# A change to a kernel

A Trainium2 kernel in raw Bass. Each change is traced through the code before it is run; then its result is given, and at the end why.

## The inputs

From the reference program:

~~~python
kernel_name = 'mk_decoder_postln_d4_seqx_r8_480f0d'
~~~

The reference program's inputs, by name, type and shape:

~~~text
x: float32 [8, 256, 256]
ctx_2048: float32 [8, 64, 256]
mask_BxS2_bk0: bool [8, 64]
L0_attn_W_qkv: float32 [768, 256]
L0_attn_b_qkv: float32 [768]
L0_attn_W_out: float32 [256, 256]
L0_attn_b_out: float32 [256]
L0_xattn_Wq: float32 [256, 256]
L0_xattn_bq: float32 [256]
L0_xattn_Wkv: float32 [256, 512]
L0_xattn_bkv: float32 [512]
L0_xattn_Wp: float32 [256, 256]
L0_xattn_bp: float32 [256]
L0_ffn_w1: float32 [704, 256]
L0_ffn_w2: float32 [704, 256]
L0_ffn_w3: float32 [256, 704]
L1_attn_w_qkv: float32 [5120, 256]
L1_attn_w_o: float32 [256, 2048]
L1_attn_q_norm_w: float32 [128]
L1_attn_q_norm_b: float32 [128]
L1_attn_k_norm_w: float32 [128]
L1_attn_k_norm_b: float32 [128]
L1_xattn_wq: float32 [256, 256]
L1_xattn_bq: float32 [256]
L1_xattn_wkv: float32 [512, 256]
L1_xattn_bkv: float32 [512]
L1_xattn_wp: float32 [256, 256]
L1_xattn_bp: float32 [256]
L1_ffn_w1: float32 [1024, 256]
L1_ffn_g1: float32 [256]
L1_ffn_w2: float32 [1024, 256]
L1_ffn_g2: float32 [256]
L1_ffn_w3: float32 [256, 1024]
L1_ffn_g3: float32 [1024]
L2_attn_Wq: float32 [256, 256]
L2_attn_Wk: float32 [256, 256]
L2_attn_Wv: float32 [256, 256]
L2_attn_Wo: float32 [256, 256]
L2_attn_rms_w: float32 [256]
L2_xattn_Wq: float32 [256, 256]
L2_xattn_Wg: float32 [256, 256]
L2_xattn_bg: float32 [256]
L2_xattn_Wkv: float32 [512, 256]
L2_xattn_Wo: float32 [256, 256]
L2_ffn_gate_w: float32 [1024, 256]
L2_ffn_gate_b: float32 [1024]
L2_ffn_val_w: float32 [1024, 256]
L2_ffn_val_b: float32 [1024]
L2_ffn_out_w: float32 [256, 1024]
L2_ffn_out_b: float32 [256]
L3_attn_Wq: float32 [256, 4096]
L3_attn_Wk: float32 [256, 512]
L3_attn_Wv: float32 [256, 512]
L3_attn_Wo: float32 [4096, 256]
L3_attn_q_norm_w: float32 [128]
L3_attn_k_norm_w: float32 [128]
L3_ffn_w_gate: float32 [1024, 256]
L3_ffn_w_up: float32 [1024, 256]
L3_ffn_w_down: float32 [256, 1024]
~~~

## The kernel

This version passes the check below. Parts that the changes do not touch are left out, as marked.

~~~python
from contextlib import ExitStack
import numpy as np
import concourse.bass as bass
from concourse import mybir
P = 128
SEQS = 8
TOK = 256
TT = TOK // P
DM = 256
KC = DM // P
CTX = 64
HEADS = 16
DH = DM // HEADS
PAD = 32
PCH = HEADS * PAD // P
WIDE = 128
# ... lines 17 to 29 left out
AX = mybir.AxisListType
BLOBS = [
# ... lines 32 to 54 left out
    return sum(columns(s) for _, s in entries)
class Views(dict):
    def __init__(self, tile, entries):
        at = 0
# ... lines 59 to 69 left out
        self.eng, self.own, self.count = eng, own, {}
    def __call__(self, ins, sem=None, free=False):
        sem = self.own if sem is None else sem
# ... lines 73 to 76 left out
class Core:
# ... lines 78 to 82 left out
        self.X = self.sb("X", [P, (SEQS + 2) * TT, DM])
# ... lines 84 to 96 left out
        self.On = self.sb("On", [P, TT, DM])
# ... lines 98 to 102 left out
        self.ps = ctx.enter_context(nc.psum_tensor("ps", [P, 8, 512], F32))
        self.loaded = [ctx.enter_context(nc.semaphore(f"loaded_{name}")) for name, _ in BLOBS]
    def sb(self, name, shape, dt=F32):
        return self.ctx.enter_context(self.nc.sbuf_tensor("s_" + name, shape, dt))
    def bank(self, n, dt=F32):
        b = self.ps[:, n, :]
        return b if dt is F32 else b.bitcast(dt)
class Sublayer:
    def __init__(self, core, n):
        self.core, self.nc = core, core.nc
# ... lines 113 to 125 left out
    def sb(self, name, shape, dt=F32):
        return self.ctx.enter_context(self.nc.sbuf_tensor(f"{self.tag}_{name}", shape, dt))
    def sem(self, *names):
        new = [self.ctx.enter_context(self.nc.semaphore(f"{self.tag}_{name}")) for name in names]
        self.sems += new
        return new
    def clear(self):
        with self.nc.Block() as block:
            @block.gpsimd
            def _(pool):
                numbers = sorted(s.num for s in self.sems)
                first = numbers[0]
                for n, after in zip(numbers, numbers[1:] + [None]):
                    if after != n + 1:
                        pool.sem_clear(range(first, n + 1))
                        first = after
# ... lines 142 to 144 left out
    def pe_turn_x(self, pe, bank=0, t=0):
# ... lines 146 to 152 left out
    def act_xT(self, a, bank=0, t=0):
# ... lines 154 to 167 left out
    def pe_project_on(self, pe, w, bank=1, t=0, tiles=range(TT)):
# ... lines 169 to 179 left out
    def vec_norm(self, v, i, bank, bias=None, apart=False):
# ... lines 181 to 203 left out
    def vec_norm_scale(self, v, at, t=0):
# ... lines 205 to 210 left out
    def vec_add_y(self, v, at, bank, bias, t=0):
# ... lines 212 to 219 left out
            def _(pe):
                self.pe_turn_on(pe)
                self.pe_project_on(pe, w)
            @block.scalar
            def _(a):
                self.act_oT(a)
            @block.vector
            def _(eng):
                v = Counted(eng, self.vec_step)
                self.vec_add_y(v, SEQS, 1, bias)
                self.vec_norm_of(v, SEQS)
            @block.gpsimd
            def _(g):
                self.pool_rstd(g)
# ... lines 234 to 237 left out
            def _(eng):
                self.vec_norm_of(Counted(eng, self.vec_step), SEQS)
            @block.gpsimd
            def _(g):
                self.pool_rstd(g)
# ... lines 243 to 247 left out
def over(ap, n):
    return ap.rearrange("p (o d) -> p o d", o=1).broadcast_to([ap.shape[0], n, ap.shape[1]])
def spread(ap, n):
    return ap.rearrange("p (h o) -> p h o", o=1).broadcast_to([ap.shape[0], ap.shape[1], n])
def project(pe, out, lhs, rhs, n=KC):
    for k in range(n):
        last = pe.matmul(out, lhs(k), rhs(k), start=(k == 0), stop=(k == n - 1))
    return last
def causal_scores(pe, c, bank, q, k, K=slice(0, P)):
# ... lines 257 to 260 left out
        last = pe.matmul(out[:, j * P:(j + 1) * P], c.idb[:], c.causal[:], start=False, stop=True)
# ... lines 262 to 269 left out
    U = SEQS * PAIRS
# ... lines 271 to 288 left out
        qT = S.sb("qT", [P, 2, 2, KC, TOK])
        kT = S.sb("kT", [P, 2, KC, TOK])
        V = S.sb("V", [P, 2, TT, HEADS * PAD])
        OT = S.sb("OT", [P, 2, 4, TOK])
        pr = S.sb("probs", [P, 4, 2, 3 * P])
# ... lines 294 to 301 left out
        halves = side.rearrange("p (j d) -> p j d", j=2)
# ... lines 303 to 366 left out
                    v(e.tensor_tensor(heads_of(V[:, i % 2, j, :])[:, :, 0:DH], heads_of(halves[:, j, :]), heads_of(w["bv"]), ALU.add),
                      side_vec if j == TT - 1 else None, free=True)
# ... lines 369 to 379 left out
            def _(sp):
                prefetch(sp)
# ... lines 382 to 497 left out
            def _(g):
                g.wait_ge(S.loaded, 16)
                for i in range(SEQS):
                    if i:
                        g.wait_ge(side_vec, vec_through(("Y", i - 1)))
                        S.pool_rstd(g, i - 1)
                    g.tensor_tensor(Xb[:], c.X[:, (i + 1) * TT:(i + 2) * TT, :], over(w["bo"], TT), ALU.add).then_inc(xb_ready, 1)
                S.pool_rstd(g, SEQS - 1)
# ... lines 506 to 510 left out
    v(e.tensor_reduce(am, heads_of(x), AX.X, ALU.max, apply_absolute_value=True))
# ... lines 512 to 515 left out
def sublayer_l0_cross(core, n, prefetch):
    nc, c = core.nc, core
    KEYS = SEQS * CTX
    KT = KEYS // P
    ROWS = 4 * DH
    QCH = HEADS * ROWS // P
    PAIRS = TT * HEADS // 2
    U = SEQS * PAIRS
# ... lines 524 to 545 left out
    with Sublayer(core, n) as S:
        w = S.w
        row = S.sb("row", [P, TT, DM])
        kx = c.oT
        tmp = S.sb("tmp", [P, TT, DM])
# ... lines 551 to 554 left out
        kT = S.sb("kT", [P, QCH, KEYS], BF16)
        qT = S.sb("qT", [P, 2, QCH, TOK], BF16)
# ... lines 557 to 562 left out
        sm = S.sb("sums", [P, 2, 2 * HEADS])
# ... lines 564 to 570 left out
        turned = S.sem("turned_0", "turned_1", "turned_2", "turned_3")
        ctxT = c.k["cT"].rearrange("p k b m -> p k (b m)")
        side = c.bank(7)
        halves = side.rearrange("p (j d) -> p j d", j=2)
# ... lines 575 to 635 left out
                v(e.tensor_tensor(row[:], halves, over(w["bq"], TT), ALU.add), side_vec)
# ... lines 637 to 663 left out
        with nc.Block() as block:
            @block.sync
            def _(sp):
                prefetch(sp)
                for p in range(U):
                    sp.wait_ge(exp_ready, p + 1)
                    if p >= 4:
                        sp.wait_ge(o_made, p - 3)
                    sp.dma_start_transpose(out=pT[:, p % 4].rearrange("p x (t q) -> p (x t) q", q=P), in_=flat(pf[:, p % 4])).then_inc(
                        turned[p % 4], 16)
# ... lines 674 to 731 left out
            def _(a):
                def exps(p):
# ... lines 734 to 737 left out
                    for x in range(2):
                        at = j * HEADS + 2 * m + x
# ... lines 740 to 762 left out
            def _(eng):
                v = Counted(eng, S.vec_step)
                def maxima(p):
# ... lines 766 to 768 left out
                    for x in range(2):
                        at = j * HEADS + 2 * m + x
# ... lines 771 to 787 left out
                    v(eng.tensor_tensor(x, c.bank(t)[:, 0:DM], w["bk"], ALU.add))
                    quantize_heads(v, x, am[:, 0:HEADS], ks[:, 0, :], inv[:, 0:HEADS], tmp[:, 0, :])
                    v(eng.tensor_tensor(heads_of(x), heads_of(tmp[:, 0, :]), spread(ks[:, 0, :], DH), ALU.mult), k_rows)
                for f in range(KC):
                    eng.wait_ge(vT_ready, f + 1)
                    a_, s_, i_ = (vsc[:, f, x:x + 1] for x in range(3))
# ... lines 794 to 887 left out
    NS = SEQS
# ... lines 889 to 899 left out
            def _(sp):
                prefetch(sp)
            @block.tensor
            def _(pe):
                mean_pe(pe)
            @block.scalar
            def _(a):
                mean_act(a)
                ternary_act(a)
            @block.vector
            def _(eng):
                v = Counted(eng, S.vec_step)
                mean_vec(v)
                v(eng.tensor_scalar(mean[:, 0:3], mean[:, 0:3], 1e-8, None, ALU.add))
                ternary_vec(v)
# ... lines 915 to 952 left out
            def _(a):
                S.act_xT(a)
                for s in range(NS):
                    for m in range(FCH):
                        g = FCH * s + m
                        a.wait_ge(gates_made, g + 1)
                        if g >= 2:
                            a.wait_ge(h_ready, g - 1)
                        a.activation(sg[0:rows[m], g % 2, :], c.bank(2 + g % 4)[0:rows[m], 0:TOK],
                                     ACT.Sigmoid).then_inc(sig_ready, 1)
                    if s + 1 < NS:
                        S.act_xT(a, t=s + 1)
# ... lines 965 to 999 left out
            def _(g):
                for t in range(NS):
                    S.pool_rstd(g, t)
        S.clear()
def sublayer_ternary_ffn(core, n, prefetch, kind):
# ... lines 1005 to 1014 left out
    with Sublayer(core, n) as S:
# ... lines 1016 to 1032 left out
        if norms:
            xs = S.sb("xs", [P, DM])
# ... lines 1035 to 1041 left out
        (sums_ready, sums_made, inv_ready, part_ready, w_ready, xi_ready, xi_turned, xiT_ready, gu_made, silu_ready, gu_used,
         hscale_ready, hround_ready, hiT_ready, y_tile, xscale_ready, xround_ready) = S.sem(
            "sums_ready", "sums_made", "inv_ready", "part_ready", "w_ready", "xi_ready", "xi_turned", "xiT_ready", "gu_made",
            "silu_ready", "gu_used", "hscale_ready", "hround_ready", "hiT_ready", "y_tile", "xscale_ready", "xround_ready")
        last_sums_ready, rows_done = S.sem("last_sums_ready", "rows_done")
        last_stage = kind == "L3F"
        if norms:
            ln_ready, xsum_ready, xmean_ready, xrr_ready, hsum_ready, hmean_ready, hrr_ready = S.sem(
                "ln_ready", "xsum_ready", "xmean_ready", "xrr_ready", "hsum_ready", "hmean_ready", "hrr_ready")
        if biases:
            pre_ready, = S.sem("pre_ready")
        if hadamard:
            u_ready, u_turned, uT_ready, had_made = S.sem("u_ready", "u_turned", "uT_ready", "had_made")
        hq_turned = S.sem("hq_turned_0", "hq_turned_1")
# ... lines 1056 to 1061 left out
        with nc.Block() as block:
# ... lines 1063 to 1142 left out
            def _(a):
                def square_input(t):
                    if t:
                        a.wait_ge(xsum_ready, t)
                    a.activation(xs[:], row(t), ACT.Square, accum_out=ss[:, t, 0:1]).then_inc(xsum_ready, 1)
                def silu(t, hf):
# ... lines 1149 to 1152 left out
                    else:
# ... lines 1154 to 1156 left out
                        a.activation(gt[:, g % 2, :], c.bank(1 + 2 * (g % 2)), ACT.Silu,
                                     scale=f[:, t, 0:1]).then_inc(silu_ready, 1)
# ... lines 1159 to 1166 left out
                def round_hidden(t):
# ... lines 1168 to 1174 left out
                    a.activation(hq[:, t % 2, :], x, ACT.Copy, scale=rq[:, t, 2:3]).then_inc(hround_ready, 1)
                def prepare(m):
                    a.wait_ge(inv_ready, 1)
                    if norms:
                        a.activation(parts[m], parts[m], ACT.Tanh, scale=inv[:, m:m + 1]).then_inc(part_ready, 1)
                    elif m == 1:
                        a.activation(parts[1], parts[1], ACT.Identity, bias=c.magic[:, 0:1], scale=inv[:, 1:2]).then_inc(part_ready, 1)
                    elif m == 2:
                        a.activation(parts[2], parts[2], ACT.Identity, bias=c.magic[:, 0:1], scale=inv[:, 2:3]).then_inc(part_ready, 1)
# ... lines 1184 to 1191 left out
                if norms:
                    a.wait_ge(inv_ready, 1)
                    a.activation(lnp[:, 0:3], mean[:, 0:3], ACT.Ln, bias=c.ones[:, 0:1]).then_inc(ln_ready, 1)
                    a.activation(lnm[:, 0:3], mean[:, 0:3], ACT.Ln, bias=c.ones[:, 0:1], scale=-1.0).then_inc(ln_ready, 1)
# ... lines 1196 to 1233 left out
            def _(eng):
# ... lines 1235 to 1352 left out
                def norm(t):
                    eng.wait_ge(S.rstd_ready, t + 1)
                    v(eng.tensor_scalar(row(t), c.R[:, t % 2, :], c.mv[:, t % 2, 0:1], c.rs[:, t % 2:t % 2 + 1],
                                        ALU.subtract, ALU.mult), rows_done)
                eng.wait_ge(S.loaded, 16)
                v(eng.tensor_reduce(tot[:, 0:1], parts[0], AX.X, ALU.add, apply_absolute_value=True), sums_ready, free=True)
# ... lines 1359 to 1370 left out
                if norms:
                    eng.wait_ge(ln_ready, 2)
                    v(eng.tensor_tensor(wsc[:, 0:3], lnp[:, 0:3], lnm[:, 0:3], ALU.subtract))
# ... lines 1374 to 1415 left out
        S.clear()
def sublayer_l1_cross(core, n, prefetch):
    nc, c = core.nc, core
# ... lines 1419 to 1424 stand in the diff
        w = S.w
        tmp = S.sb("tmp", [P, TT, DM])
        wqT = S.sb("wqT", [P, KC, DM])
        wpT = S.sb("wpT", [P, KC, DM])
# ... lines 1429 to 1438 stand in the diff
        xs, os_ = (S.sb(x, [P, 2, TT]) for x in ("xscale", "oscale"))
        xn, on = (S.sb(x, [P, TT, DM], I16) for x in ("xn", "on"))
        bqs = S.sb("bqs", [P, KC])
        Ob = S.sb("Ob", [P, TT, DM])
        Xb = c.Xc
        mx = S.sb("mx", [P, U, HC])
        ri = S.sb("ri", [P, PAIRS, 2])
        (w_ready, w_turned, w_taken, ctx_ready, kv_made, xq_ready, q_made, q_ready, kd_ready, vd_ready, scores_made, diff_ready,
         exp_ready, turned, turned_ready, o_made, o_read, x_scaled, x_rounded, o_scaled, o_rounded, xb_ready, bqs_ready) = S.sem(
# ... lines 1448 to 1453 stand in the diff
            v(e.tensor_scalar(sc[:], am[:], 1.0 / 127.0, 1e-8, ALU.mult, ALU.max))
            v(e.reciprocal(inv[:], sc[:]))
            for k in range(TT):
                v(e.tensor_scalar(tmp[:, k, :], x[:, k, :], inv[:, k:k + 1], MAGIC, ALU.mult, ALU.add), free=k == 0)
            for k in range(TT):
                v(e.tensor_scalar(out[:, k, :], tmp[:, k, :], MAGIC, sc[:, k:k + 1], ALU.subtract, ALU.mult), sem, free=k == 0)
        def row_scales(v, out, x, sem):
            e = v.eng
            v(e.tensor_reduce(am[:], x, AX.X, ALU.max, apply_absolute_value=True))
            v(e.tensor_scalar(out[:, 0, :], am[:], 1.0 / 127.0, 1e-8, ALU.mult, ALU.max))
            v(e.reciprocal(out[:, 1, :], out[:, 0, :]), sem, free=True)
        def act_quantize(a, out, x, whole, scales, rounded, first, ready):
            for k in range(TT):
                a.activation(whole[:, k, :], x[:, k, :], ACT.Copy, scale=scales[:, 1, k:k + 1]).then_inc(rounded, 1)
            for k in range(TT):
# ... lines 1469 to 1476 stand in the diff
            a.wait_ge(o_scaled, i + 1)
            if i:
                a.wait_ge(S.oT_made, i)
            act_quantize(a, c.On, Ob[:], on, os_, o_rounded, TT * i, S.on_ready)
        def pe_turn_xq(pe, t=0):
            pe.wait_ge(xq_ready, TT * (t + 1))
# ... lines 1483 to 1485 left out
            for k in range(KC):
                for j in range(TT):
                    last = pe.transpose(xt[:, k, j * P:(j + 1) * P], Xq[:, j, k * P:(k + 1) * P], c.k["ident"])
            last.then_inc(S.xT_made, 1)
        def pe_q(pe, t=0):
            pe.wait_ge(S.xT_ready, t + 1)
            for ch in range(KC):
                last = project(pe, c.bank(0)[:, ch * TOK:(ch + 1) * TOK], lambda k: wqT[:, k, ch * P:(ch + 1) * P],
                               lambda k: c.XT[:, k, :])
            last.then_inc(q_made, 1)
        def act_q(a, b, t=0):
            a.wait_ge(q_made, t + 1)
            for ch in range(KC):
                a.activation(qT[:, b, ch, :], c.bank(0)[:, ch * TOK:(ch + 1) * TOK], ACT.Identity, bias=bqs[:, ch:ch + 1],
# ... lines 1500 to 1506 stand in the diff
        with nc.Block() as block:
            @block.sync
            def _(sp):
                prefetch(sp)
            @block.vector
# ... lines 1512 to 1539 stand in the diff
                for ch in range(KC):
# ... lines 1541 to 1552 stand in the diff
                        pe.wait_ge(w_taken, t - 1)
# ... lines 1554 to 1600 stand in the diff
                    pe.wait_ge(turned_ready, u + 1)
                    if b and u % U == 0:
                        pe.wait_ge(vd_ready, b)
# ... lines 1604 to 1615 left out
                    if i:
                        pe.wait_ge(S.y_read, i)
                    S.pe_project_on(pe, wpT, 7, i)
# ... lines 1619 to 1626 stand in the diff
                        values(u - 2)
                    if r == 0 and b + 1 < NS:
                        pe_turn_xq(pe, b)
# ... lines 1630 to 1636 left out
            def _(a):
                def take(u):
                    a.wait_ge(turned, u + 1)
                    if u >= 2:
                        a.wait_ge(o_made, u - 1)
                    a.copy(pT[:, u % 2, :], c.bank(3)).then_inc(turned_ready, 1)
                act_xq(a, 1, 0)
                for u in range((NS + 2) * U):
# ... lines 1645 to 1651 stand in the diff
                        if b:
                            a.wait_ge(q_made, b)
                        S.act_xT(a, t=b)
# ... lines 1655 to 1658 left out
                    if r == 3 and b + 2 < NS:
                        act_xq(a, b + 2, b + 1)
# ... lines 1661 to 1663 left out
                        S.act_oT(a, 6, b - 1)
            @block.vector
            def _(eng):
# ... lines 1667 to 1678 stand in the diff
                        eng.wait_ge(o_rounded, TT * b)
                        eng.wait_ge(S.on_ready, TT * b)
                    for j in range(TT):
                        o = c.bank(1 + j)[:, 0:PAIRS * VW].rearrange("p (g c) -> p g c", g=PAIRS)
                        v(eng.reciprocal(ri[:], o[:, :, 2 * DH:]))
                        v(eng.tensor_tensor(Ob[:, j, :].rearrange("p (g u d) -> p g u d", u=2, d=DH),
                                            o[:, :, 0:2 * DH].rearrange("p g (u d) -> p g u d", u=2),
                                            ri[:].rearrange("p g (u o) -> p g u o", o=1).broadcast_to([P, PAIRS, 2, DH]),
                                            ALU.mult), o_read if j else None)
                    row_scales(v, os_, Ob[:], o_scaled)
                def residual(i):
                    eng.wait_ge(S.y_made, i + 1)
# ... lines 1691 to 1697 stand in the diff
                        differences(u)
                    if r == 0 and b >= 3:
# ... lines 1700 to 1704 left out
                    if r == 3 and b + 2 < NS:
                        eng.wait_ge(xq_ready, TT * (b + 1))
                        row_scales(v, xs, c.X[:, (b + 3) * TT:(b + 4) * TT, :], x_scaled)
            @block.gpsimd
            def _(g):
                for b in range(NS + 2):
                    if b + 1 < NS:
                        if b:
                            g.wait_ge(scores_made, U * b)
                            g.wait_ge(o_made, U * b)
                        pool_keys_values(g, (b + 1) % 2, b + 1)
                    if b >= 2:
                        if b > 2:
                            g.wait_ge(S.y_read, b - 2)
                        g.tensor_tensor(Xb[:], c.X[:, (b - 1) * TT:b * TT, :], over(w["bp"], TT), ALU.add).then_inc(xb_ready, 1)
                        S.pool_rstd(g, b - 2)
        S.clear()
def sublayer_grouped_attn(core, n, prefetch, kind):
# ... lines 1723 to 1725 left out
    KV, REP = 4, H // 4
    NG = H // 4
    HALF = WIDE // 2
    U = SEQS * H
# ... lines 1730 to 1742 left out
    before = {(i, g): tasks[k - 1][1:] if k else None for k, (_, i, g) in enumerate(tasks)}
# ... lines 1744 to 1763 left out
    with Sublayer(core, n) as S:
        w = S.w
        G1 = S.sb("G1", [P, 2, TT, WIDE])
        G2 = S.sb("G2", [P, 2, TT, WIDE])
        GB = S.sb("GB", [P, 2, TT, WIDE]) if gated else None
# ... lines 1769 to 1782 left out
        qT = S.sb("qT", [P, 2, 4, TOK])
        kT = S.sb("kT", [P, 2, KV, TOK])
        V = S.sb("V", [P, 2, TT, KV * WIDE])
        if gated:
            at = width(BLOBS[n + 1][1])
            GT = c.region[(n + 1) % 2][:, at:at + H * TOK].rearrange("p (h t) -> p h t", h=H)
        OT = S.sb("OT", [P, 4, TOK])
        pr = S.sb("probs", [P, 4, 3 * P])
        prT = S.sb("probsT", [P, 2, 3 * P])
        nmx, sm, ri = (S.sb(x, [P, H, TT]) for x in ("negmax", "sums", "rsums"))
        (v_made, v_ready, rows_made, sq_ready, stat_ready, pow_ready, nmr_ready, normed,
         rot_ready, side_made, side_taken, scores_made, max_ready, exp_ready, probs_ready, probs_turned, probsT_ready,
         o_made, o_used, part_made, part_added) = S.sem(
# ... lines 1796 to 1805 left out
        def pe_rows(pe, i, g, j):
# ... lines 1807 to 1815 left out
            project(pe, c.bank(j), lambda k: XT(i)[:, k, j * P:(j + 1) * P], lambda k: wt[:, k, :]).then_inc(
# ... lines 1817 to 1839 left out
        def act_side(a, x):
# ... lines 1841 to 1847 left out
            else:
                if i:
                    a.wait_ge(o_used, (i - 1) * H + g + 2)
                a.activation(GT[:, g:g + 2, :].rearrange("p h t -> p (h t)"), c.bank(2), ACT.Tanh, scale=0.5).then_inc(side_taken, 1)
# ... lines 1852 to 1861 left out
        def act_norm(a, i, g, j):
# ... lines 1863 to 1866 left out
            for s in range(4):
                last = a.activation(qn[:, j, s * P:(s + 1) * P], c.bank(j)[:, s * P:(s + 1) * P], ACT.Identity,
                                    scale=rstd[:, j, 4 * slot(g) + s:4 * slot(g) + s + 1], bias=nmr[:, j, s:s + 1])
# ... lines 1870 to 1925 left out
        with nc.Block() as block:
            @block.sync
            def _(sp):
                prefetch(sp)
            @block.tensor
            def _(pe):
                def scores(u):
                    i, h = u // H, u % H
                    g, s = h // 4 + 1, h % 4
                    if s % 2 == 0:
                        pe.wait_ge(side_taken, side_order["half", i, g, s // 2] + 1)
                    if u >= 2:
                        pe.wait_ge(max_ready, u - 1)
                    bank = c.bank(4 + u % 2)
                    pe.matmul(bank[:, 0:P], qT[:, g % 2, s, 0:P], kT[:, i % 2, h // REP, 0:P], start=True, stop=True)
                    pe.matmul(bank[:, P:3 * P], qT[:, g % 2, s, P:TOK], kT[:, i % 2, h // REP, :], start=True,
                              stop=True).then_inc(scores_made, 1)
                def turn(u):
# ... lines 1944 to 1946 left out
                    turn_probs(pe, c.bank(6), pr[:, u % 4, :], c.k["ident"]).then_inc(probs_turned, 1)
# ... lines 1948 to 1984 left out
            def _(a):
                def exps(u):
# ... lines 1987 to 1990 left out
                    for j in range(TT):
                        cols = slice(0, P) if j == 0 else slice(P, 3 * P)
                        last = a.activation(pr[:, u % 4, cols], ms[:, u % 2, cols], ACT.Exp, bias=nmx[:, h, j:j + 1],
                                            scale=-1.0, accum_out=sm[:, h, j:j + 1])
                    last.then_inc(exp_ready, 1)
# ... lines 1996 to 2025 left out
            def _(eng):
                v = Counted(eng, S.vec_step)
                def maxima(u):
# ... lines 2029 to 2032 left out
                    eng.wait_ge(scores_made, u + 1)
                    if u >= 2:
                        eng.wait_ge(exp_ready, u - 1)
                    s = c.bank(4 + u % 2)
                    for j in range(TT):
                        cols = slice(0, P) if j == 0 else slice(P, 3 * P)
                        last = eng.tensor_tensor_reduce(
                            out=ms[:, u % 2, cols], in0=s[:, cols], in1=hidden[:, P - j * P:2 * P],
                            scale=-1.0 if gated else nrs[:, j, 4 + h:5 + h], scalar=3e38, op0=ALU.add, op1=ALU.min,
# ... lines 2042 to 2045 left out
                def normalize(u):
                    eng.wait_ge(exp_ready, u + 1)
# ... lines 2048 to 2113 left out
            def _(p):
                for s in STEPS:
                    for i, g, j in stats_after.get(s - (not gated), []):
                        pool_pow(p, i, g, j)
                    if s >= H and (s - 6) % H == 0 and s - 6 <= U:
                        S.pool_rstd(p, (s - 6) // H - 1)
        S.clear()
def sublayer_l2_attn(core, n, prefetch):
    nc, c = core.nc, core
    HALF = DH // 2
    U = HEADS // 2
    NS = SEQS
    with Sublayer(core, n) as S:
# ... lines 2127 to 2131 left out
        qT = S.sb("qT", [P, 2, 2, PCH, TOK])
# ... lines 2133 to 2155 left out
        def vec_rotate(v, m, j, t=0):
# ... lines 2157 to 2160 left out
            sw, s_, x_ = heads_of(t2[:]), heads_of(sin), heads_of(x)
# ... lines 2162 to 2178 left out
            g.tensor_tensor(heads_of(kr[:]), heads_of(rp[:, 1, 0, :]), spread(w["kd"], PAD), ALU.mult).then_inc(decayed, 1)
        def pe_piece(pe, x, t=0):
# ... lines 2181 to 2187 left out
            for ch in range(2 if x < 4 else PCH):
                for j in range(TT if x < 4 else 1):
                    src = rp[:, x // 2, j, (x % 2 * 2 + ch) * P:(x % 2 * 2 + ch + 1) * P] if x < 4 else qr[:, ch * P:(ch + 1) * P]
                    at = ch * TOK + j * P if x < 4 else ch * P
# ... lines 2192 to 2228 left out
        def vec_sum(v, at, t=0):
# ... lines 2230 to 2236 left out
            def _(sp):
                prefetch(sp)
            @block.vector
            def _(eng):
                v = Counted(eng, S.vec_step)
                v(eng.memset(rp[:], 0.0))
                eng.wait_ge(S.loaded, 16)
                for m, j in ((0, 0), (1, 0), (0, 1), (1, 1)):
                    vec_rotate(v, m, j)
                for k in range(PCH):
                    v(eng.tensor_scalar(w["wo"][:, k, :], w["wo"][:, k, :], w["rms"][:, k:k + 1], None, ALU.mult))
                v(eng.memset(OT[:], 0.0))
                v(eng.memset(sq[:], 0.0))
                vec_kv(v)
            @block.gpsimd
            def _(g):
                g.memset(V[:], 0.0).then_inc(v_ready, 1)
                pool_decay(g)
            @block.tensor
            def _(pe):
                pe.wait_ge(S.loaded, 16)
                pe_turn_rows(pe, 0)
                for j in range(TT):
                    pe_qk(pe, j)
                pe_v(pe)
                for x in range(5):
                    pe_piece(pe, x)
                pe.wait_ge(v_ready, TT + 1)
                pe_kv(pe, 0)
            @block.scalar
            def _(a):
                S.act_xT(a)
                a.wait_ge(v_ready, 1)
                act_v(a, 0)
                for x in range(5):
                    act_piece(a, 0, x)
        S.clear()
        with nc.Block() as block:
            @block.tensor
            def _(pe):
# ... lines 2277 to 2279 left out
                def scores(p):
# ... lines 2281 to 2285 left out
                    for x in range(2):
                        for j in range(TT):
                            t = slice(j * P, (j + 1) * P)
                            for u in (2 * p, 2 * p + 1):
                                at, chunks = heads(u)
# ... lines 2291 to 2294 left out
                def values(p):
# ... lines 2296 to 2307 left out
                    for x, ch in enumerate(chunks):
                        for j in range(TT):
                            for u in (2 * p, 2 * p + 1):
                                at, _ = heads(u)
# ... lines 2312 to 2370 left out
            def _(eng):
                v = Counted(eng, S.vec_step)
                def decay(u):
# ... lines 2374 to 2377 left out
                    for x in range(2):
                        s_ = c.bank(4 + u % 2)[:, x * TOK:(x + 1) * TOK].rearrange("p (j t) -> p j t", j=TT)
# ... lines 2380 to 2398 left out
            def _(g):
                for b in range(NS):
                    pool_squares(g, b, 2 * b)
                    pool_rs(g, b)
                    pool_decay(g, b)
                    S.pool_rstd(g, b)
# ... lines 2405 to 2407 left out
            def _(pe):
                for j in range(TT):
                    pe_y(pe, j)
                pe_squares(pe)
            @block.vector
            def _(eng):
                v = Counted(eng, S.vec_step)
                vec_variance(v)
                vec_sum(v, SEQS)
                S.vec_norm_of(v, SEQS)
            @block.gpsimd
            def _(g):
                pool_squares(g, 0, 0)
                pool_rs(g)
                S.pool_rstd(g)
        S.clear()
def sublayer_l2_cross(core, n, prefetch):
    nc, c = core.nc, core
    HC = HEADS // KC
    CW = P + HC
    NS = SEQS
    with Sublayer(core, n) as S:
# ... lines 2430 to 2433 left out
        KV = S.sb("KV", [P, 2, KC, CW])
# ... lines 2435 to 2444 left out
            def _(sp):
                prefetch(sp)
# ... lines 2447 to 2463 left out
            def _(a):
                for m in range(SEQS // 2):
                    a.wait_ge(k_min, m + 1)
                    a.activation(ke[:, m], km[:, m], ACT.Exp).then_inc(k_exp, 1)
# ... lines 2468 to 2527 left out
            def _(a):
                for s in range(NS + 3):
                    if s >= 3:
                        S.act_oT(a, 5, s - 3)
                    t = s - 1
                    if 0 <= t < NS:
                        a.wait_ge(q_min, t + 1)
                        a.activation(qe[:], qm[:], ACT.Exp).then_inc(q_exp, 1)
                        a.wait_ge(g_sum, t + 1)
                        a.activation(gt[:, t % 2], gt[:, t % 2], ACT.Tanh, scale=0.5).then_inc(g_ready, 1)
                    if s < NS:
                        S.act_xT(a, t=s)
# ... lines 2540 to 2582 left out
            def _(g):
                for s in range(NS + 3):
                    if s < NS:
                        if s:
                            g.wait_ge(S.xT_made, s)
                        g.tensor_copy(c.Xc[:], c.X[:, bass.ds((s + 1) * TT, TT), :]).then_inc(S.x_copied, 1)
                        if s >= 2:
                            g.wait_ge(o_made, s - 1)
                        g.tensor_copy(KV[:, s % 2].rearrange("p f d -> p (f d)"),
                                      KVall[:, s].rearrange("p f d -> p (f d)")).then_inc(kv_copied, 1)
                    if s >= 3:
                        S.pool_rstd(g, s - 3)
# ... lines 2595 to 2597 left out
    NS = SEQS
# ... lines 2599 to 2606 left out
        pr = S.sb("pr", [P, TT, CTX])
        pT = S.sb("pT", [CTX, TT, P])
        nmx, sm, ri = (S.sb(x, [P, 2, TT]) for x in ("negmax", "sums", "rsums"))
        ci_ready, scores_made, max_ready, exp_ready, turned, turned_ready = S.sem(
            "ci_ready", "scores_made", "max_ready", "exp_ready", "turned", "turned_ready")
        with nc.Block() as block:
            @block.sync
            def _(sp):
                prefetch(sp)
                sp.wait_ge(S.loaded, 16)
            @block.vector
            def _(eng):
                v = Counted(eng, S.vec_step)
                v(eng.tensor_copy(mk[:], c.mask[:].bitcast(U8)))
                v(eng.tensor_scalar(mn[:], mk[:], -NEG, NEG, ALU.mult, ALU.add))
                v(eng.tensor_reduce(valid[:], heads_of(mk[:], SEQS), AX.X, ALU.max))
                v(eng.tensor_scalar(mk[:], mk[:], float(DM) ** -0.5, None, ALU.mult))
# ... lines 2624 to 2727 left out
        core = Core(nc, ctx)
        x_loaded = ctx.enter_context(nc.semaphore("x_loaded"))
        made = ctx.enter_context(nc.semaphore("made"))
        core.x_rest = ctx.enter_context(nc.semaphore("x_rest"))
        core.stored = ctx.enter_context(nc.semaphore("stored"))
        core.out = out.rearrange("b (t p) d -> p (b t) d", p=P)
# ... lines 2734 to 2739 left out
            def _(sp):
                rows = x.rearrange("b (t p) d -> p (b t) d", p=P)
                sp.dma_start(core.const[:], const).then_inc(x_loaded, 16)
                sp.dma_start(core.X[:, TT:2 * TT, :], rows[:, 0:TT, :]).then_inc(x_loaded, 16)
                load(sp, START)
                sp.dma_start(core.X[:, 2 * TT:(SEQS + 1) * TT, :], rows[:, TT:, :]).then_inc(core.x_rest, 16)
                sp.dma_start(core.mask[:], mask).then_inc(core.x_rest, 16)
                sp.wait_ge(x_loaded, 32)
                if START:
                    sp.wait_ge(core.x_rest, 32)
            @block.gpsimd
            def _(g):
                g.memset(core.ones[:], 1.0)
                g.memset(core.mhalf[:], -0.5)
                g.memset(core.magic[:], MAGIC)
                g.memset(core.X[:, 0:TT, :], 0.0)
                g.memset(core.X[:, (SEQS + 1) * TT:, :], 0.0)
            @block.vector
            def _(v):
                v.wait_ge(x_loaded, 32)
                v.tensor_copy(core.idb[:], core.k["ident"])
                v.tensor_copy(core.idh[:], core.k["ident"])
                v.tensor_copy(core.causal[:], core.k["causal"])
# ... lines 2763 to 2767 left out
            def _(sp):
                if STOP < len(SUBLAYERS):
                    for i in range(SEQS):
                        store(core, sp, i)
                sp.wait_ge(core.stored, 16 * SEQS)
# ... lines 2773 to 2782 left out
def _layout(a):
# ... lines 2784 to 2796 left out
    halves = np.concatenate([np.arange(0, WIDE, 2), np.arange(1, WIDE, 2)])
# ... lines 2798 to 2805 left out
    W = a["L1_attn_w_qkv"].T
# ... lines 2807 to 2877 left out
~~~

## The check

Each version is built for the chip and then run in the instruction-level simulator with its race detector on. The run must end, and the outputs must be finite and agree with the reference within bounds. A version can fail by a data race, a semaphore race, a deadlock, NaN or inf, wrong values, a read of memory that it has not written, or a refusal by the build. The simulator fills memory that was never written with NaN and refuses most reads of bytes that still belong to an earlier tile. The race detector takes semaphore waits and drains, with what follows from them, as order. Queue order serves between TensorE's matmuls and transposes, except in the row-tile case below; on another engine it does not order a compute instruction's write after an earlier compute instruction's read, whatever the distance. It also counts as data races, when nothing orders them, two engines on one PSUM bank and 32-partition quadrant, reads included; two matmuls from different row tiles of one tiling mode into one bank and quadrant; and two Pool instructions in which different Q7 cores both read or both write the same 16 partitions, the cores being counted from each operand's start partition. A wait on an engine's compute instruction covers its earlier compute instructions. Most reads of SBUF or PSUM bytes last written under another tensor's name are refused, padding included.

## Change 1, to the kernel above

~~~diff
--- before.py
+++ after.py
@@ -1419,6 +1419,8 @@
     HC = HEADS // KC
     PAIRS = HEADS // 2
     VW = 2 * DH + 2
+    HALF = P // 2
+    WIDE = HC // 2 * CTX
     U = TT * KC
     NS = SEQS
     with Sublayer(core, n) as S:
@@ -1429,10 +1431,11 @@
         ctx2 = S.sb("ctx2", [P, KC, SEQS, 2, CTX])
         kT = S.sb("kT", [P, KC, SEQS + 1, CTX])
         Vall = S.sb("Vall", [P, SEQS + 1, PAIRS, VW])
-        kd = S.sb("kd", [P, 2, KC, HC, CTX])
+        kd = S.sb("kd", [P, 2, KC, HC // 2, CTX])
+        own = S.sb("own", [P, HC // 2])
         Vd = S.sb("Vd", [P, 2, PAIRS, VW])
         qT = S.sb("qT", [P, 2, KC, TOK])
-        pr = S.sb("pr", [P, 2, HC * CTX])
+        pr = S.sb("pr", [P, 4, HC * CTX])
         pT = S.sb("pT", [P, 2, HC * CTX])
         Xq = S.sb("Xq", [P, TT, DM])
         am, sc, inv = (S.sb(x, [P, TT]) for x in ("am", "sc", "inv"))
@@ -1448,6 +1451,9 @@
             "w_ready", "w_turned", "w_taken", "ctx_ready", "kv_made", "xq_ready", "q_made", "q_ready", "kd_ready", "vd_ready",
             "scores_made", "diff_ready", "exp_ready", "turned", "turned_ready", "o_made", "o_read", "x_scaled", "x_rounded", "o_scaled",
             "o_rounded", "xb_ready", "bqs_ready")
+        x0_scaled, x1_scaled, kt_ready, ones_ready, v_biased, v_masked = S.sem("x0_scaled", "x1_scaled", "kt_ready", "ones_ready",
+                                                                              "v_biased", "v_masked")
+        biased = (tmp, Ob)
         def quantize_rows(v, out, x, sem):
             e = v.eng
             v(e.tensor_reduce(am[:], x, AX.X, ALU.max, apply_absolute_value=True))
@@ -1469,8 +1475,8 @@
                 a.wait_ge(rounded, first + k + 1)
                 a.activation(out[:, k, :], whole[:, k, :], ACT.Copy, scale=scales[:, 0, k:k + 1]).then_inc(ready, 1)
         def act_xq(a, seq, i):
-            a.wait_ge(x_scaled, i + 1)
             if i:
+                a.wait_ge(x_scaled, i)
                 a.wait_ge(S.xT_made, i)
             act_quantize(a, Xq, c.X[:, (seq + 1) * TT:(seq + 2) * TT, :], xn, xs, x_rounded, TT * i, xq_ready)
         def act_on(a, i):
@@ -1500,7 +1506,7 @@
                              scale=DH ** -0.5).then_inc(q_ready, 1)
         def pool_keys_values(g, b, at):
             for ch in range(KC):
-                last = g.tensor_tensor(kd[:, b, ch], over(kT[:, ch, at, :], HC), spread(w["hm"], CTX), ALU.mult)
+                last = g.tensor_tensor(kd[:, b, ch], over(kT[:, ch, at, :], HC // 2), spread(own[:], CTX), ALU.mult)
             last.then_inc(kd_ready, 1)
             g.tensor_copy(Vd[:, b].rearrange("p g c -> p (g c)"), Vall[:, at].rearrange("p g c -> p (g c)")).then_inc(vd_ready, 1)
         rows = [w["wq"][:, t:t + 1, :] for t in range(KC)] + [w["wp"][:, t:t + 1, :] for t in range(KC)]
@@ -1512,28 +1518,28 @@
             def _(eng):
                 v = Counted(eng, S.vec_step)
                 eng.wait_ge(S.loaded, 16)
+                row_scales(v, xs, c.X[:, TT:2 * TT, :], x0_scaled)
                 quantize_rows(v, w["wq"], w["wq"], w_ready)
                 quantize_rows(v, w["wp"], w["wp"], w_ready)
+                v(eng.tensor_scalar(bqs[:], w["bq"], DH ** -0.5, None, ALU.mult), bqs_ready, free=True)
+                v(eng.tensor_reduce(own[:], w["hm"].rearrange("p (x h) -> p h x", x=2), AX.X, ALU.add))
                 v(eng.memset(kT[:, :, SEQS, :], 0.0), free=True)
+                eng.wait_ge(kv_made, 1)
+                for ch in range(KC):
+                    v(eng.tensor_scalar(kT[:, ch, 0:SEQS, :], c.bank(ch).rearrange("p (s m) -> p s m", s=SEQS),
+                                        w["bk"][:, ch:ch + 1], None, ALU.add), kt_ready, free=True)
                 v(eng.memset(Vall[:, SEQS], 0.0), free=True)
                 for u in range(2):
                     v(eng.tensor_scalar(Vall[:, 0:SEQS, :, 2 * DH + u], c.ones[:, 0:SEQS * PAIRS].rearrange("p (s g) -> p s g", s=SEQS),
-                                        w["um"][:, u:u + 1], None, ALU.mult), free=True)
-                eng.wait_ge(kv_made, 1)
-                for ch in range(KC):
-                    v(eng.tensor_scalar(kT[:, ch, 0:SEQS, :], c.bank(ch).rearrange("p (s m) -> p s m", s=SEQS),
-                                        w["bk"][:, ch:ch + 1], None, ALU.add))
-                for s_ in range(SEQS):
-                    eng.wait_ge(kv_made, 2 + s_ // 2)
-                    t_ = tmp[:, s_ % 2, :]
-                    v(eng.tensor_tensor(t_, c.bank(2 + s_ // 2)[:, (s_ % 2) * DM:(s_ % 2 + 1) * DM], w["bv"], ALU.add))
-                    for u in range(2):
-                        v(eng.tensor_scalar(Vall[:, s_, :, u * DH:(u + 1) * DH],
-                                            t_.rearrange("p (g u d) -> p g u d", u=2, d=DH)[:, :, u, :], w["um"][:, u:u + 1], None,
-                                            ALU.mult))
-                v(eng.memset(c.On[:], 0.0))
-                v(eng.tensor_scalar(bqs[:], w["bq"], DH ** -0.5, None, ALU.mult), bqs_ready, free=True)
-                row_scales(v, xs, c.X[:, TT:2 * TT, :], x_scaled)
+                                        w["um"][:, u:u + 1], None, ALU.mult), ones_ready, free=True)
+                eng.wait_ge(xq_ready, TT)
+                row_scales(v, xs, c.X[:, 2 * TT:3 * TT, :], x1_scaled)
+                for p in range(SEQS // 2):
+                    eng.wait_ge(kv_made, 2 + p)
+                    if p >= 2:
+                        eng.wait_ge(v_masked, 2 * (p - 1))
+                    v(eng.tensor_tensor(biased[p % 2][:], c.bank(2 + p).rearrange("p (s d) -> p s d", s=2), over(w["bv"], 2),
+                                        ALU.add), v_biased)
             @block.tensor
             def _(pe):
                 pe.wait_ge(S.loaded, 16)
@@ -1541,12 +1547,6 @@
                     last = project(pe, c.bank(ch), lambda k: w["wk"][:, k, ch * P:(ch + 1) * P],
                                    lambda k: c.k["cT"][:, k].rearrange("p s m -> p (s m)"))
                 last.then_inc(kv_made, 1)
-                pe.wait_ge(ctx_ready, 2)
-                for s_ in range(SEQS):
-                    last = project(pe, c.bank(2 + s_ // 2)[:, (s_ % 2) * DM:(s_ % 2 + 1) * DM],
-                                   lambda k: ctx2[:, k, s_].rearrange("p r m -> p (r m)"), lambda k: w["wv"][:, k, :])
-                    if s_ % 2:
-                        last.then_inc(kv_made, 1)
                 pe.wait_ge(w_ready, 4)
                 for t, row in enumerate(rows):
                     if t >= 2:
@@ -1554,47 +1554,71 @@
                     for k in range(KC):
                         last = pe.transpose(c.bank(6 + t % 2)[:, k * P:(k + 1) * P], row[:, 0, k * P:(k + 1) * P], c.k["ident"])
                     last.then_inc(w_turned, 1)
+                pe.wait_ge(kt_ready, KC)
                 pe_turn_xq(pe)
+                pe.wait_ge(ctx_ready, 2)
+                def context_values(p):
+                    for s_ in range(2 * p, 2 * p + 2):
+                        last = project(pe, c.bank(2 + p)[:, (s_ % 2) * DM:(s_ % 2 + 1) * DM],
+                                       lambda k: ctx2[:, k, s_].rearrange("p r m -> p (r m)"), lambda k: w["wv"][:, k, :])
+                    last.then_inc(kv_made, 1)
+                context_values(0)
                 pe.wait_ge(w_taken, KC)
                 pe_q(pe)
+                for p in range(1, SEQS // 2):
+                    context_values(p)
             @block.scalar
             def _(a):
+                a.wait_ge(x0_scaled, 1)
+                act_xq(a, 0, 0)
                 for t in range(len(rows)):
                     a.wait_ge(w_turned, t + 1)
                     out = (wqT if t < KC else wpT)[:, :, (t % KC) * P:(t % KC + 1) * P]
                     a.copy(out, c.bank(6 + t % 2)[:, 0:KC * P].rearrange("p (k t) -> p k t", k=KC)).then_inc(w_taken, 1)
-                act_xq(a, 0, 0)
                 S.act_xT(a)
+                def mask_values(p):
+                    a.wait_ge(v_biased, p + 1)
+                    for u in range(2):
+                        a.activation(Vall[:, 2 * p:2 * p + 2].rearrange("p s g c -> p (s g) c")[:, :, u * DH:(u + 1) * DH],
+                                     biased[p % 2][:].rearrange("p t (g u d) -> p (t g) u d", u=2, d=DH)[:, :, u, :], ACT.Copy,
+                                     scale=w["um"][:, u:u + 1]).then_inc(v_masked, 1)
+                mask_values(0)
                 a.wait_ge(bqs_ready, 1)
                 act_q(a, 0)
+                for p in range(1, SEQS // 2):
+                    mask_values(p)
             @block.gpsimd
             def _(g):
                 for u in range(2):
                     g.tensor_copy(ctx2[:, :, :, u, :], c.k["cT"]).then_inc(ctx_ready, 1)
-        S.clear()
-        with nc.Block() as block:
-            @block.gpsimd
-            def _(g):
+                g.memset(c.On[:], 0.0)
+                g.wait_ge(kt_ready, KC)
+                g.wait_ge(ones_ready, 2)
+                g.wait_ge(v_masked, 2)
                 pool_keys_values(g, 0, 0)
         S.clear()
         with nc.Block() as block:
             @block.tensor
             def _(pe):
-                def scores(u):
-                    b, j, ch = u // U, u // KC % TT, u % KC
-                    if b and u % U == 0:
+                def scores(p):
+                    b, j = p // TT, p % TT
+                    if b and j == 0:
                         pe.wait_ge(q_ready, KC * b)
                         pe.wait_ge(kd_ready, b)
-                    if u >= 2:
-                        pe.wait_ge(diff_ready, u - 1)
-                    pe.matmul(c.bank(4 + u % 2), qT[:, b % 2, ch, j * P:(j + 1) * P], kd[:, b % 2, ch].rearrange("p h m -> p (h m)"),
-                              start=True, stop=True).then_inc(scores_made, 1)
+                    if p:
+                        pe.wait_ge(diff_ready, KC * p)
+                    for ch in range(KC):
+                        for x in range(2):
+                            r = slice(x * HALF, (x + 1) * HALF)
+                            last = pe.matmul(c.bank(4 + x)[:, ch * WIDE:(ch + 1) * WIDE], qT[r, b % 2, ch, j * P:(j + 1) * P],
+                                             kd[r, b % 2, ch].rearrange("p h m -> p (h m)"), start=True, stop=True)
+                    last.then_inc(scores_made, KC)
                 def turn(u):
                     pe.wait_ge(exp_ready, u + 1)
                     if u:
                         pe.wait_ge(turned_ready, u)
                     for g in range(4):
-                        last = pe.transpose(c.bank(3)[:, g * P:(g + 1) * P], pr[:, u % 2, g * P:(g + 1) * P], c.k["ident"])
+                        last = pe.transpose(c.bank(3)[:, g * P:(g + 1) * P], pr[:, u % 4, g * P:(g + 1) * P], c.k["ident"])
                     last.then_inc(turned, 1)
                 def values(u):
                     b, j, ch = u // U, u // KC % TT, u % KC
@@ -1619,8 +1643,8 @@
                 scores(0)
                 for u in range((NS + 2) * U):
                     b, r = u // U, u % U
-                    if u + 1 < NS * U:
-                        scores(u + 1)
+                    if u % 2 and u + 1 < NS * U:
+                        scores((u + 1) // KC)
                     if 1 <= u <= NS * U:
                         turn(u - 1)
                     if 2 <= u < NS * U + 2:
@@ -1645,7 +1669,7 @@
                     b, r = u // U, u % U
                     if u < NS * U:
                         a.wait_ge(diff_ready, u + 1)
-                        a.activation(pr[:, u % 2, :], pr[:, u % 2, :], ACT.Exp).then_inc(exp_ready, 1)
+                        a.activation(pr[:, u % 4, :], pr[:, u % 4, :], ACT.Exp).then_inc(exp_ready, 1)
                     if 1 <= u <= NS * U:
                         take(u - 1)
                     if r == 0 and b + 1 < NS:
@@ -1667,12 +1691,13 @@
                 v = Counted(eng, S.vec_step)
                 def differences(u):
                     eng.wait_ge(scores_made, u + 1)
-                    s_ = c.bank(4 + u % 2).rearrange("p (h m) -> p h m", h=HC)
-                    v(eng.tensor_reduce(mx[:, u % U, :], s_, AX.X, ALU.max))
-                    if u >= 2:
-                        eng.wait_ge(turned, u - 1)
-                    v(eng.tensor_tensor(pr[:, u % 2, :].rearrange("p (h m) -> p h m", h=HC), s_, spread(mx[:, u % U, :], CTX),
-                                        ALU.subtract), diff_ready, free=True)
+                    s_ = c.ps[:, 4:6, u % 2 * WIDE:(u % 2 + 1) * WIDE].rearrange("p x (h m) -> p x h m", m=CTX)
+                    m_ = mx[:, u % U, :].rearrange("p (x h) -> p x h", x=2)
+                    v(eng.tensor_reduce(m_, s_, AX.X, ALU.max))
+                    if u >= 4:
+                        eng.wait_ge(turned, u - 3)
+                    v(eng.tensor_tensor(pr[:, u % 4, :].rearrange("p (x h m) -> p x h m", x=2, m=CTX), s_,
+                                        m_.rearrange("p x (h o) -> p x h o", o=1).broadcast_to([P, 2, HC // 2, CTX]), ALU.subtract), diff_ready, free=True)
                 def outputs(b):
                     eng.wait_ge(o_made, U * (b + 1))
                     if b:
@@ -1691,7 +1716,6 @@
                     eng.wait_ge(xb_ready, i + 1)
                     v(eng.tensor_tensor(c.R[:], Xb[:], c.bank(7).rearrange("p (j d) -> p j d", j=TT), ALU.add), S.y_read)
                     S.vec_norm_stats(v)
-                row_scales(v, xs, c.X[:, 2 * TT:3 * TT, :], x_scaled)
                 for u in range((NS + 2) * U + 1):
                     b, r = u // U, u % U
                     if u < NS * U:
~~~

### Trace

1. Hunks in order, effects only.
- Locals `HALF = 64` and `WIDE = HC // 2 * CTX`. With HEADS 16 and KC 2, HC is 8, so `WIDE` is 256.
- `kd` drops to `[P, 2, KC, 4, CTX]`, `own` `[P, 4]` is new, and `pr` goes from 2 to 4 slots.
- Six new semaphores and `biased = (tmp, Ob)`.
- `act_xq` waits `x_scaled >= i`, only for i > 0.
- `pool_keys_values` masks with `own` instead of `w["hm"]`.
- Block 1 vector: x0 scales first, `bqs`, `own`, kT, ones, x1 scales, and a bias loop over banks 2..5.
- Block 1 PE: context values move after the weight turns. ScalarE masks V. Pool clears `c.On` and builds kd/Vd slot 0. One block and one clear are removed.
- Block 2: `scores(p)` writes banks 4 and 5 by row halves, `scores_made` rises by KC, `differences` reads both banks, `pr` is indexed `u % 4`, and the opening `row_scales` is gone.

2. Space. `kd` was 2·2·8·64·4 = 8192 bytes per partition and becomes 4096. `pr` goes from 4096 to 8192. `own` adds 16 bytes plus padding. Growth is negligible and the total cannot be formed from the printed lines.

3. Is `own` right? `"p (x h) -> p h x", x=2` with an add over x gives own[p,h] = hm[p,h] + hm[p,h+4]. With hm marking head p//16, rows 0..63 select heads 0..3 and rows 64..127 select heads 4..7. The half x=0 contracts rows 0..63 into bank 4 and x=1 contracts rows 64..127 into bank 5. Column ch·256 + h·64 + m then holds head 4x+h. `pr` is written as `(x h m)`, which is head order 0..7, as `turn` and the pair-wise values need. The filling of hm is in left-out lines, but its use as a head mask agrees with this.

4. Row tiles. The operands start at partition 0 or 64 with K = 64, which are legal positions. Bank 4 only receives tile row 0 and bank 5 only tile row 64, for both ch. Do two row tiles share a bank and quadrant? `c.bank(4 + x)` with `r` tied to the same x closes that. The second `start=True` in a bank clears bits, not data (the Trainium skill, PSUM page), and each group is a single matmul, so columns 0..255 survive.

5. PSUM reuse. `scores(0)` raises `scores_made` to 2, then `differences(0)` and `(1)` wait 1 and 2. The increment sits on the last matmul, x=1. TensorE matmuls complete in program order by the skill's TensorE page, and the check lets a wait cover earlier instructions, so x=0 is included. `scores(1)` waits `diff_ready >= 2`, so both readers are finished. `scores(15)` waits 30. No vector read overlaps a PE write there.
The increment of 2 departs from the skill's overview, which lists compute increments of 1. Whether the builder accepts 2 is not shown. The wait values 1 and 2 are both met by one jump, without ambiguity.

6. Operand shapes. `c.ps[:, 4:6, ...]` becomes [P,2,4,64], reduced to [P,2,4]; `m_` is [P,2,4]. The subtraction uses three free dimensions. `outputs` already has a `tensor_tensor` with [P, PAIRS, 2, DH], so the rank is encodable. Only one input is in PSUM.

7. `pr` slots. u=4 rewrites slot 0 after `turned >= 1`, which is turn(0). u=31 waits 28, which is turn(27), slot 3. Exp and turn both use `u % 4`. The `mx` slot is rewritten four u later, with waited reduces between.

8. Block 1 scales. ScalarE waits `x0_scaled >= 1`, and `row_scales` waits its first two steps before the reciprocal that carries the increment. Can the x1 scales overwrite `xs` too early? `eng.wait_ge(xq_ready, TT)` follows both ScalarE reads of it. `x1_scaled` has no waiter, and `act_xq(a, 1, 0)` runs in the next block. For i = b+1 it waits `x_scaled >= b+1`: the vector's row_scales at b=0 is the first increment and at b=5 the sixth. Counts agree after the opening call was removed.

9. Block 1 banks. Bank 0 holds the K projection until the vector reads it. `pe.wait_ge(kt_ready, KC)` stands before `pe_turn_xq`. Banks 2..5 are written once each; banks 6/7 serve the weight turns. `tmp` was last used by the second quantization, whose last step waits. `biased` slot 0 is rewritten at p=2 after `v_masked >= 2`, and slot 1 at p=3 after 4, matching two increments per `mask_values`.

10. Vall. The ScalarE output [P,16,16] at stride 34 receives s=2p+t, pair g, half u, the same mapping as the removed loop. Copy with a per-partition scale also appears in `act_quantize`. The vector writes only columns 2·DH+u and the spare slot SEQS, so nothing overlaps.

11. Pool. It waits `kt_ready` 2, `ones_ready` 2 and `v_masked` 2 before reading kT slot 0, `own` and Vall slot 0. The `own` reduction precedes the kt_ready increments on the vector queue and is waited. Later mask writes touch Vall 2 and up. `c.On` is cleared before block 2. All operands start at partition 0, so core shares match.

12. Cycle test in block 1: PE needs w_ready 4, w_taken and kt_ready, all fed without V. Context p=0 precedes `pe_q`; ScalarE runs `S.act_xT`, then mask 0, then `act_q`. The vector's xq_ready wait is met by ScalarE's first work. p=2 needs mask 0, and p=3 needs mask 1, which comes after `act_q`, fed by `pe_q` ahead of context 1. No cycle.

13. Cycle test in block 2. PE at u=4b+1 now waits `diff_ready >= 4b+2`, one more than before. `outputs(b-1)` needs `values(4b-1)`, issued later in that same trip. If `outputs` ran at r == 0 this would cycle; at r 1, 2 or 3 it does not. The line is left out. A stage lag of two makes r == 1 the natural place, but the printed text does not settle it. The vector work at r == 0 from b = 3 on rests on y(b-3); the vector loop ending at b = 10 with PE ending at b = 9 places that y a group earlier, so it is clear. At u=4b+3, `scores(2b+2)` waits for q and kd of b+1 at the same trip as before.

14. Reuse of kd: Pool waits `scores_made >= U*b`, which still means every p below 2b is done. kd_ready, vd_ready and q_ready from block 1 are zeroed by the remaining `S.clear()`.

15. Weighing: no fault is established. Open points are the unseen position of `outputs` (a deadlock if at r == 0) and the increment of 2. The riskiest new access is the two-bank read against half-row matmuls, closed by `pe.wait_ge(diff_ready, KC * p)`. The forecast is that this version should pass.

Verdict before the run: it passes the check (chance of passing: 80 in 100).

### Result

The version passed the check. It also gave the right result on a Trainium2 chip.

## Why change 1 passed

A near version failed with a data race:

~~~text
PsumBankConflict: PSUM bank conflict (core 0): PE WRITE(ps) and the earlier PE WRITE(ps) both use PSUM bank 4, partitions 0-31, and nothing orders them: the earlier instruction is PE instruction #5306 and engine PE is only synchronized with PE instructions through #5305. PSUM collision: two Tensor Engine matmuls from different row tiles (stationary operands at SBUF partitions 0 and 32, tiling mode 32x128) write the same PSUM bank quadrant (partitions 0-127 and 0-127) without ordering. The PE array runs different row tiles of one tiling mode concurrently; on trn2 this is NRT error 1004 (PSUM_COLLISION) at 4 or more fp32 columns per matmul and silently wrong sums at 1-2 columns.
[cut]
~~~

From that version to this one (the hunks that bear on the fault; 3 others are left out):

~~~diff
--- before.py
+++ after.py
@@ -1420,4 +1420,6 @@
     PAIRS = HEADS // 2
     VW = 2 * DH + 2
+    HALF = P // 2
+    WIDE = HC // 2 * CTX
     U = TT * KC
     NS = SEQS
@@ -1606,12 +1608,10 @@
                     if p:
                         pe.wait_ge(diff_ready, KC * p)
-                    for s_ in range(4):
-                        for ch in range(KC):
-                            g = (s_ + 2 * ch) % 4
-                            r = slice(2 * DH * g, 2 * DH * (g + 1))
-                            last = pe.matmul(c.bank(4 + ch)[:, g * P:(g + 1) * P], qT[r, b % 2, ch, j * P:(j + 1) * P],
-                                             kd[r, b % 2, ch].rearrange("p u m -> p (u m)"), start=True, stop=True)
-                            if s_ == 3:
-                                last.then_inc(scores_made, 1)
+                    for ch in range(KC):
+                        for x in range(2):
+                            r = slice(x * HALF, (x + 1) * HALF)
+                            last = pe.matmul(c.bank(4 + x)[:, ch * WIDE:(ch + 1) * WIDE], qT[r, b % 2, ch, j * P:(j + 1) * P],
+                                             kd[r, b % 2, ch].rearrange("p h m -> p (h m)"), start=True, stop=True)
+                    last.then_inc(scores_made, KC)
                 def turn(u):
                     pe.wait_ge(exp_ready, u + 1)
@@ -1692,10 +1692,11 @@
                 def differences(u):
                     eng.wait_ge(scores_made, u + 1)
-                    s_ = c.bank(4 + u % 2).rearrange("p (h m) -> p h m", h=HC)
-                    v(eng.tensor_reduce(mx[:, u % U, :], s_, AX.X, ALU.max))
+                    s_ = c.ps[:, 4:6, u % 2 * WIDE:(u % 2 + 1) * WIDE].rearrange("p x (h m) -> p x h m", m=CTX)
+                    m_ = mx[:, u % U, :].rearrange("p (x h) -> p x h", x=2)
+                    v(eng.tensor_reduce(m_, s_, AX.X, ALU.max))
                     if u >= 4:
                         eng.wait_ge(turned, u - 3)
-                    v(eng.tensor_tensor(pr[:, u % 4, :].rearrange("p (h m) -> p h m", h=HC), s_, spread(mx[:, u % U, :], CTX),
-                                        ALU.subtract), diff_ready, free=True)
+                    v(eng.tensor_tensor(pr[:, u % 4, :].rearrange("p (x h m) -> p x h m", x=2, m=CTX), s_,
+                                        m_.rearrange("p x (h o) -> p x h o", o=1).broadcast_to([P, 2, HC // 2, CTX]), ALU.subtract), diff_ready, free=True)
                 def outputs(b):
                     eng.wait_ge(o_made, U * (b + 1))
~~~

The easiest break is in `scores(p)`, where contractions over part of the rows put several row tiles in the PE array. The message states the rule: the array runs different row tiles of one tiling mode concurrently, so two of them writing one PSUM bank quadrant need ordering. The PSUM page says the same, and TensorE queue order does not serve across row tiles.

The near version wrote `c.bank(4 + ch)` with `r = slice(2 * DH * g, 2 * DH * (g + 1))`. Bank 4 thus took row groups g = 0, 1, 2, 3 in turn, with only a bank-5 matmul between. The message names bank 4 with stationary operands at partitions 0 and 32, which fits g = 0 then g = 1 (that pair is likely, since loop indices are not printed). Separate columns and alternating banks did not help.

Here `c.bank(4 + x)` takes its bank from the same `x` that sets `r`. Partitions 0 to 63 write only bank 4 and partitions 64 to 127 only bank 5, for both `ch`. The two matmuls in a bank share a row tile, so queue order serves. `differences` reads both banks through `c.ps[:, 4:6, ...]`, and `pe.wait_ge(diff_ready, KC * p)` holds back the next overwrite.

The trace in hindsight. The forecast was right. Step 4 decided it: it asked whether two row tiles share a bank and closed that with the tie between `c.bank(4 + x)` and `r`. Step 5 closed the reader side.

Step 13 rested on left-out lines for where `outputs` is called, and step 3 on an unseen filling of `hm`. The pass settles three doubts: no deadlock arises from `outputs`, an increment of `KC` (2) on a matmul is accepted, and the folded mask gives right values. The chip run separately confirms the result there.

To carry over. When a matmul is split by contraction rows so that several row tiles run, check that no two row tiles of one tiling mode write one PSUM bank and quadrant unless a wait or an explicit drain orders them; different columns, or another bank's matmul in between, do not order two row tiles in one bank and quadrant.
